# Moving the first-half expert combine into the second half's routed expert run: its staging buffers, PSUM banks, waits and load schedule

A Trainium2 kernel in raw Bass for eight cores, reviewed for correctness before it was run.

## The reference

~~~python
import numpy as np
import jax
import jax.numpy as jnp
def _softmax(x, axis=-1):
    return jax.nn.softmax(x, axis=axis)
def _gelu(x):
    return jax.nn.gelu(x, approximate=True)
def _silu(x):
    return jax.nn.silu(x)
def _sigmoid(x):
    return jax.nn.sigmoid(x)
def _layernorm(x, axis=-1, eps=1e-5):
    m = jnp.mean(x, axis=axis, keepdims=True)
    v = jnp.var(x, axis=axis, keepdims=True)
    return (x - m) / jnp.sqrt(v + eps)
def _scatter_add(tgt, idx, src, axis=0):
    return tgt.at[idx].add(src)
def _segment_sum(src, seg, n):
    return jax.ops.segment_sum(src, seg, n)
kernel_name = 'mk_sandwich_d1_jaxref_1024_5518d8'
def setup_inputs(seed: int = 0):
    np.random.seed(seed)
    _w = jnp.asarray
    def _L0_attn_setup():
        import jax, jax.numpy as jnp
        from jax import lax
        import numpy as np
        D_MODEL = 1024
        D_STATE = 16
        D_CONV = 4
        EXPAND = 2
        D_INNER = EXPAND * D_MODEL
        B, L = (2, 2048)
        key = jax.random.key(seed)
        ks = jax.random.split(key, 8)
        s = 0.02
        x = jax.random.normal(ks[0], (B, L, D_MODEL), dtype=jnp.float32)
        in_proj_w = jax.random.normal(ks[1], (D_MODEL, 2 * D_INNER), dtype=jnp.float32) * s
        conv_w = jax.random.normal(ks[2], (D_INNER, 1, D_CONV), dtype=jnp.float32) * 0.2
        conv_b = jax.random.normal(ks[3], (D_INNER,), dtype=jnp.float32) * 0.02
        x_proj_w = jax.random.normal(ks[4], (D_INNER, 2 * D_STATE + 1), dtype=jnp.float32) * s
        dt_w = jax.random.normal(ks[5], (D_INNER,), dtype=jnp.float32) * 0.1
        dt_b = jnp.full((D_INNER,), -2.0, dtype=jnp.float32)
        A_log = jnp.log(jnp.broadcast_to(jnp.arange(1, D_STATE + 1, dtype=jnp.float32), (D_INNER, D_STATE)))
        Dp = jnp.ones((D_INNER,), dtype=jnp.float32)
        out_proj_w = jax.random.normal(ks[6], (D_INNER, D_MODEL), dtype=jnp.float32) * s
        return {'x': x, 'in_proj_w': in_proj_w, 'conv_w': conv_w, 'conv_b': conv_b, 'x_proj_w': x_proj_w, 'dt_w': dt_w, 'dt_b': dt_b, 'A_log': A_log, 'D': Dp, 'out_proj_w': out_proj_w}
    _L0_attn_in = _L0_attn_setup()
    def _L0_ffn_setup():
        import jax, jax.numpy as jnp
        import numpy as np
        B, L, D = (2, 2048, 1024)
        E = 15
        H = D * 1
        K = 3
        T = 1.0
        key = jax.random.key(seed)
        ks = jax.random.split(key, 12)
        s = 0.02
        return {'x': jax.random.normal(ks[0], (B, L, D), dtype=jnp.float32), 'router_W': jax.random.normal(ks[1], (D, E), dtype=jnp.float32) * s, 'router_b': jnp.zeros((E,), dtype=jnp.float32), 'sW1': jax.random.normal(ks[2], (D, H), dtype=jnp.float32) * s, 'sb1': jnp.zeros((H,), dtype=jnp.float32), 'sW2': jax.random.normal(ks[3], (H, D), dtype=jnp.float32) * s, 'sb2': jnp.zeros((D,), dtype=jnp.float32), 'eW1': jax.random.normal(ks[4], (E, D, H), dtype=jnp.float32) * s, 'eb1': jnp.zeros((E, H), dtype=jnp.float32), 'eW2': jax.random.normal(ks[5], (E, H, D), dtype=jnp.float32) * s, 'eb2': jnp.zeros((E, D), dtype=jnp.float32)}
    _L0_ffn_in = _L0_ffn_setup()
    _d = {
        "L0_attn_x": _L0_attn_in["x"],
        "L0_attn_in_proj_w": _L0_attn_in["in_proj_w"],
        "L0_attn_conv_w": _L0_attn_in["conv_w"],
        "L0_attn_conv_b": _L0_attn_in["conv_b"],
        "L0_attn_x_proj_w": _L0_attn_in["x_proj_w"],
        "L0_attn_dt_w": _L0_attn_in["dt_w"],
        "L0_attn_dt_b": _L0_attn_in["dt_b"],
        "L0_attn_A_log": _L0_attn_in["A_log"],
        "L0_attn_D": _L0_attn_in["D"],
        "L0_attn_out_proj_w": _L0_attn_in["out_proj_w"],
        "L0_ffn_router_W": _L0_ffn_in["router_W"],
        "L0_ffn_router_b": _L0_ffn_in["router_b"],
        "L0_ffn_sW1": _L0_ffn_in["sW1"],
        "L0_ffn_sb1": _L0_ffn_in["sb1"],
        "L0_ffn_sW2": _L0_ffn_in["sW2"],
        "L0_ffn_sb2": _L0_ffn_in["sb2"],
        "L0_ffn_eW1": _L0_ffn_in["eW1"],
        "L0_ffn_eb1": _L0_ffn_in["eb1"],
        "L0_ffn_eW2": _L0_ffn_in["eW2"],
        "L0_ffn_eb2": _L0_ffn_in["eb2"],
    }
    _x0 = _d["L0_attn_x"]
    _d["L0_attn_x"] = jax.random.normal(jax.random.fold_in(jax.random.key(seed), 1), (8, 2048, 1024), dtype=_x0.dtype)
    del _x0
    return _d
def reference(L0_attn_x, L0_attn_in_proj_w, L0_attn_conv_w, L0_attn_conv_b, L0_attn_x_proj_w, L0_attn_dt_w, L0_attn_dt_b, L0_attn_A_log, L0_attn_D, L0_attn_out_proj_w, L0_ffn_router_W, L0_ffn_router_b, L0_ffn_sW1, L0_ffn_sb1, L0_ffn_sW2, L0_ffn_sb2, L0_ffn_eW1, L0_ffn_eb1, L0_ffn_eW2, L0_ffn_eb2):
    def _L0_attn_ref(x, in_proj_w, conv_w, conv_b, x_proj_w, dt_w, dt_b, A_log, D, out_proj_w):
        import jax, jax.numpy as jnp
        from jax import lax
        import numpy as np
        D_MODEL = 1024
        D_STATE = 16
        D_CONV = 4
        EXPAND = 2
        D_INNER = EXPAND * D_MODEL
        B, L = (2, 2048)
        b, l, _ = x.shape
        d_inner, d_state = A_log.shape
        d_conv = conv_w.shape[-1]
        xz = jnp.einsum('bld,de->ble', x, in_proj_w)
        x_, z = jnp.split(xz, 2, axis=-1)
        xc = jnp.transpose(x_, (0, 2, 1))
        xc = lax.conv_general_dilated(xc, conv_w, window_strides=(1,), padding=[(d_conv - 1, 0)], feature_group_count=d_inner, dimension_numbers=('NCH', 'OIH', 'NCH'))
        xc = xc + conv_b[None, :, None]
        x_ = jax.nn.silu(jnp.transpose(xc, (0, 2, 1)))
        bcd = jnp.einsum('ble,ep->blp', x_, x_proj_w)
        Bm = bcd[..., :d_state]
        C = bcd[..., d_state:2 * d_state]
        dt = jax.nn.softplus(bcd[..., -1:] * dt_w + dt_b)
        A = -jnp.exp(A_log)
        dA = jnp.exp(dt[..., None] * A)
        dBx = (dt * x_)[..., None] * Bm[:, :, None, :]
        def step(h, inp):
            dA_t, dBx_t, C_t = inp
            h = dA_t * h + dBx_t
            y_t = jnp.einsum('bdn,bn->bd', h, C_t)
            return (h, y_t)
        h0 = jnp.zeros((b, d_inner, d_state), dtype=x.dtype)
        xs = (jnp.swapaxes(dA, 0, 1), jnp.swapaxes(dBx, 0, 1), jnp.swapaxes(C, 0, 1))
        _, ys = lax.scan(step, h0, xs)
        y = jnp.swapaxes(ys, 0, 1) + x_ * D
        y = y * jax.nn.silu(z)
        return jnp.einsum('ble,ed->bld', y, out_proj_w)
    def _L0_ffn_ref(x, router_W, router_b, sW1, sb1, sW2, sb2, eW1, eb1, eW2, eb2):
        import jax, jax.numpy as jnp
        import numpy as np
        B, L, D = (2, 2048, 1024)
        E = 15
        H = D * 1
        K = 3
        T = 1.0
        b, l, d = x.shape
        n = b * l
        xt = x.reshape(n, d)
        shared = jax.nn.relu(xt @ sW1 + sb1) @ sW2 + sb2
        logits = xt @ router_W + router_b
        probs = jax.nn.softmax(logits / T, axis=-1)
        top_p, top_i = jax.lax.top_k(probs, K)
        cw = jnp.zeros((n, E), dtype=probs.dtype)
        cw = cw.at[jnp.arange(n)[:, None], top_i].set(top_p)
        h = jax.nn.relu(jnp.einsum('nd,edh->neh', xt, eW1) + eb1)
        ye = jnp.einsum('neh,ehd->ned', h, eW2) + eb2
        routed = jnp.einsum('ned,ne->nd', ye, cw)
        return (shared + routed).reshape(b, l, d)
    x = L0_attn_x
    x = x + _layernorm(_L0_attn_ref(_layernorm(x, axis=-1), L0_attn_in_proj_w, L0_attn_conv_w, L0_attn_conv_b, L0_attn_x_proj_w, L0_attn_dt_w, L0_attn_dt_b, L0_attn_A_log, L0_attn_D, L0_attn_out_proj_w), axis=-1)
    x = x + _layernorm(_L0_ffn_ref(_layernorm(x, axis=-1), L0_ffn_router_W, L0_ffn_router_b, L0_ffn_sW1, L0_ffn_sb1, L0_ffn_sW2, L0_ffn_sb2, L0_ffn_eW1, L0_ffn_eb1, L0_ffn_eW2, L0_ffn_eb2), axis=-1)
    return x
~~~

## The kernel before

This version passed the check below.

Parts that the change does not touch are left out, as marked.

~~~python
import contextlib
import numpy as np
import concourse.bass as bass
import concourse.mybir as mybir
from concourse.bass_utils import run_bass_kernel_spmd
F32 = mybir.dt.float32
F16 = mybir.dt.float16
BF16 = mybir.dt.bfloat16
I32 = mybir.dt.int32
U32 = mybir.dt.uint32
AL = mybir.AluOpType
ACT = mybir.ActivationFunctionType
AX = mybir.AxisListType
D = 1024
DI = 2048
L = 2048
NS = 16
NE = 15
NG = 16
T = 512
NQ = L // T
NB = L // 128
EPS = 1e-5
XR = 20
HB = 8
NSU = 4
NU = NSU + NE
CAP = 256
NRT = 2 * NE
SHARED = NE * CAP
LAST = 256
KC = {}
NCW = 0
# ... lines 34 to 37 left out
NFW = 728 + 3 * NRT + 6 * HB
# ... lines 39 to 45 left out
class Unit:
    def __init__(self, half, expert, part, buf, lead):
        self.half, self.expert, self.part, self.buf, self.lead = half, expert, part, buf, lead
        self.routed = expert < NE
        self.at = {}
def make_units():
    out, pieces = [], []
    def run(members, slots):
        first = len(out)
        for n, (half, expert, part, buf) in enumerate(members):
# ... lines 56 to 68 left out
        return step + 1
    def each(start, *counts):
        n = 0
        while True:
            step = start + n
            for _ in range(counts[n % len(counts)] if step < LAST + 9 else 1):
                yield step
            n = n + 1 if not LAST - 1 <= step < LAST + 8 else LAST + 9 - start
    for q in range(2):
        run([(0, 15, 2 * q, 0)], each(64 * q + 82, 2))
        run([(0, 15, 2 * q + 1, 0)], each(64 * q + 90, 1))
    run([(0, e, 0, 0) for e in range(3)], each(128 + 43, 1, 2))
    run([(1, 15, 0, 0)], each(192 + 13, 2))
    run([(1, 15, 1, 0)], each(192 + 17, 2))
    s = run([(0, e, 0, 0) for e in range(3, NE)], each(192 + 21, 3))
    s = run([(1, 15, 2, 1)], each(max(s, LAST + 9), 1))
    s = run([(1, 15, 3, 1)], each(s, 1))
    run([(1, (NE - 1 + n) % NE, 0, (0, 2, 1, 3)[n % 4]) for n in range(NE)], each(s + 8, 1))
    return out, pieces
UNITS, PIECES = make_units()
END1 = PIECES[-1][0]
def before(i):
    for k in range(i - 1, -1, -1):
        if UNITS[k].buf == UNITS[i].buf:
            return k
    return -1
def loads(i):
    return before(i) < 0 or UNITS[before(i)].expert != UNITS[i].expert
def shared(n):
    return [i for i, u in enumerate(UNITS) if not u.routed and 4 * u.half + u.part == n][0]
def routed_before(i):
    return max([k for k in range(i) if UNITS[k].routed], default=-1)
def early(i):
    return UNITS[i].at[("w1", 0)] < LAST
S14 = shared(6)
E0 = [i for i, u in enumerate(UNITS) if u.half == 1 and u.routed][0]
def comb_steps():
    out = {}
    for b in range(8):
        out[(0, b)] = UNITS[E0].at[("mT", 0)] - 8 + b
        out[(1, b)] = END1 + 5 + b
    return out
def make_plan():
    p = Plan()
    for tb in range(4):
        p.put(p.act, -1, "norm1", 0, tb)
        p.put(p.pe, -1, "lnT", 0, tb)
        p.put(p.act, -1, "ev_lnT", 0, tb)
    p.put(p.dve, -1, "diags")
    p.put(p.act, -1, "consts")
    for g in range(NG + 1):
        if g < NG:
            p.put(p.pe, -1, "xin", 0, g)
            p.put(p.act, -1, "ev_xin", 0, g)
        if g >= 1:
# ... lines 124 to 232 left out
F_KINDS = ("lnT", "xin", "conv", "zin", "xproj", "op", "x3T", "cwT")
T_KINDS = ("logit", "rank", "mT")
# ... lines 235 to 275 left out
def build_program():
# ... lines 277 to 280 left out
    def din(name, shape, dt=F32):
        return nc.dram_tensor(name, list(shape), dt, kind="ExternalInput").ap()
    def dscr(name, shape, dt):
        return nc.dram_tensor(name, list(shape), dt, kind="Internal").ap()
# ... lines 285 to 296 left out
    out_t = nc.dram_tensor("out", [L, D], F32, kind="ExternalOutput").ap()
# ... lines 298 to 309 left out
    with st:
        def sb(name, shape, dt=F32):
            return st.enter_context(nc.sbuf_tensor(name, list(shape), dt))
        def sem(name):
            return st.enter_context(nc.semaphore(name))
# ... lines 315 to 403 left out
        FB = [st.enter_context(nc.psum_tensor("ps_f%d" % i, [128, 512], F32)) for i in range(2)]
        YB = st.enter_context(nc.psum_tensor("ps_y", [128, 512], F32))
        TBK = st.enter_context(nc.psum_tensor("ps_t", [128, 512], F32))
        AB = [st.enter_context(nc.psum_tensor("ps_a%d" % i, [128, 512], F32)) for i in range(2)]
        CB = [st.enter_context(nc.psum_tensor("ps_c%d" % i, [128, 512], F32)) for i in range(2)]
# ... lines 409 to 434 left out
        block = st.enter_context(nc.Block())
        def wbuf(buf, m, piece):
            w = ((wa[:, 0, :], wa[:, 1, :]), (w_late[:, 0, :], w_late[:, 1, :]), (w_xr, w_wr), (w_zr, w_ab))[buf][m]
            return w[:, piece * 4096:(piece + 1) * 4096]
# ... lines 439 to 446 left out
        def xg(a):
            return xgu[:, a, :]
        def x3r(n):
            if n < 7:
                return x3t
            return hv[:].rearrange("p n t -> p (n t)")[:, 0:2048].bitcast(BF16).rearrange("p (k n) -> p k n", k=8)
        def usl(q, tb):
            if q < NQ - 1:
                return xgu[:, tb, :]
            return xlnT[:, 2 * tb:2 * tb + 2, :].rearrange("p a n -> p (a n)")
        def cT(h):
            room = (dg, upre)[h]
            return room[0:16].rearrange("p a n -> p (a n)")[:, 0:1024].bitcast(BF16).rearrange("p (b n) -> p b n", b=HB)
        def xc(h, b):
            if h == 0:
                return (ds[:, 0:D], ds[:, D:2 * D], zr[:, 16:20, :].rearrange("p a n -> p (a n)").bitcast(F32),
                        xr[:, 16:20, :].rearrange("p a n -> p (a n)").bitcast(F32))[b % 4]
            return (w_zr, w_ab)[b // 4][:, 2048 * (b % 4):2048 * (b % 4 + 1)].bitcast(F32)
        def cg(h, b):
            if h == 0:
                if b % 4 >= 2:
                    return w_zr[:, (b % 4 - 2) * 4096:(b % 4 - 1) * 4096]
                return (av, bv)[b % 4].rearrange("p a n t -> p (a n t)")[:, 0:4096].bitcast(BF16)
            return (wa[:, 0, :], wa[:, 1, :], w_xr, w_wr)[b // 2][:, (b % 2) * 4096:(b % 2 + 1) * 4096]
        def banks(h, b):
            return (FB, CB, AB)[b % 3]
        def fbk(task):
            return FB[od.f[task] % 2]
        XT_IX = {key: n for n, key in enumerate(od.xt)}
        XL_IX = {key: n for n, key in enumerate(od.xl)}
        X3_VAL, X2_VAL = {}, {}
        count = [0, 0]
        for n, key in enumerate(od.xl):
            count[n % 2] += key[0] == "l2"
            X3_VAL[key] = 16 * count[n % 2]
        count = [0, 0]
        for n, key in enumerate(od.xt):
            count[n % 2] += key[0] == "l2"
            X2_VAL[key] = 16 * count[n % 2]
        def last_of(ring, slot, q):
            return [k_ for m, k_ in enumerate(ring) if m % 2 == slot and k_[0] == "l2" and k_[1] <= q][-1]
# ... lines 488 to 498 left out
        def sp_prog(sy):
# ... lines 500 to 512 left out
            def load_unit(n):
                u = od.units[n]
                prev = od.units[n - 2]
                sy.wait_ge(p_f, od.f[od.unit_end[prev]] + 1)
                if prev[0] == "w" and prev[1] == 0:
                    sy.wait_ge(d_ws[n % 2], 16 * ((n - 2) // 2 + 1))
# ... lines 519 to 528 left out
            def load_dg(n):
                q, g = n // 16 + 1, n % 16
                if n >= 2:
                    sy.wait_ge(p_f, od.f[("conv", (n - 2) // 16 + 1, (n - 2) % 16)] + 1)
                sy.wait_ge(d_dgs[g % 6], 16 * (g // 6 + 1))
                sy.dma_start(dg[:, n % 2, :], scr_dg[g][:, 0:512]).then_inc(d_dg[n % 2], 16)
            def load_dd(s_):
                if s_ >= 2:
                    sy.wait_ge(p_y, 4 * (s_ - 2) + 1)
                sy.wait_ge(d_dgs[s_ % 16 % 6], 16 * (s_ % 16 // 6 + 1))
                sy.dma_start(dd[:, s_ % 2, :], scr_dg[s_ % 16][:, 512:640]).then_inc(d_dd[s_ % 2], 16)
            def store_bc(q):
                sy.wait_ge(a_bc, q + 1)
                sy.dma_start(scr_dt[q:q + 1, :], bcd[32:33, :]).then_inc(d_bcs, 16)
                sy.wait_ge(a_fev, od.f[("xproj", q)] + 1)
                sy.dma_start(scr_bc[q], bch[:]).then_inc(d_bcs, 16)
                sy.wait_ge(d_bcs, 32 * (q + 1))
# ... lines 546 to 560 left out
            def store_x2(q, tb):
                n = XT_IX[("l2", q, tb)]
                sy.wait_ge(v_x2, 4 * q + tb + 1)
                blk = 4 * q + tb
                sy.dma_start(scr_x2[blk * 128:(blk + 1) * 128, :], xt[:, n % 2, :]).then_inc(d_x2s[n % 2], 16)
# ... lines 566 to 570 left out
            def load_o3(u):
                g = (3, 11)[u]
                sy.wait_ge(p_y, 4 * (48 + g) + 1)
                sy.wait_ge(v_wdt, 48 + g + 1)
                sy.wait_ge(d_wo, 64)
                sy.dma_start(w_o3[:, u, :], scr_out[1, u]).then_inc(d_wo3[u], 16)
            def load_e(i, m, piece):
                x, k = UNITS[i], before(i)
                if k >= 0:
                    if m == 0:
                        sy.wait_ge(p_w1, 4 * k + 2 + 2 * piece)
                    else:
                        sy.wait_ge(p_c, 4 * k + 2 + 2 * piece)
                    if x.buf == 0 and early(k):
                        sy.wait_ge(d_ep[2 * m + piece], 16 * LOAD_IX[k])
                elif x.buf == 1:
                    sy.wait_ge(v_hc, LAST)
                else:
                    sy.wait_ge(p_y, LAST)
                    sy.wait_ge(p_f, od.f[("op", NQ - 1, 1, 3)] + 1)
                    if x.buf == 3:
                        sy.wait_ge(p_cb, 8)
                if x.routed:
                    sy.wait_ge(d_ce[1], 16 * 30)
                else:
                    sy.wait_ge(d_ce[0], 32)
                sy.dma_start(wbuf(x.buf, m, piece), scr_e[x.expert, m, piece]).then_inc(e_done(i, m, piece), 16)
            def store_cw(h):
                sy.wait_ge(v_cwf, 2 * h + 2)
                sy.dma_start(scr_cw[h], pr[:].rearrange("p b e -> p (b e)")).then_inc(d_cw, 16)
            def load_xc(h, b):
                for slot in range(2):
                    sy.wait_ge(d_x2s[slot], X2_VAL[last_of(od.xt, slot, 2 * h + 1)])
                if h == 0:
                    if b < 2:
                        sy.wait_ge(p_y, LAST)
                        sy.wait_ge(v_wdt, LAST // 4)
                    elif b < 4:
                        sy.wait_ge(p_y, LAST)
                        sy.wait_ge(p_f, od.f[("op", NQ - 1, 1, 3)] + 1)
                    else:
                        sy.wait_ge(d_xc[b - 4], 48)
                else:
                    last = max(i for i, u in enumerate(UNITS) if u.buf == 3)
                    if b < 4:
                        sy.wait_ge(p_w1, 4 * last + 2 * (b // 2) + 2)
                    else:
                        sy.wait_ge(p_c, 4 * last + 2 * (b // 2 - 2) + 2)
                blk = 8 * h + b
                sy.dma_start(xc(h, b), scr_x2[blk * 128:(blk + 1) * 128, :]).then_inc(d_xc[b], 16)
            def load_cg(h, b):
                if h == 0:
                    if b < 2:
                        sy.wait_ge(p_y, LAST)
                    elif b < 4:
                        sy.wait_ge(p_f, od.f[("op", NQ - 1, 1, 3)] + 1)
                    else:
                        sy.wait_ge(p_cb, b - 3)
                done = 1 + max(i for i, u in enumerate(UNITS) if u.half == h)
                for rw in range(2):
                    sy.wait_ge(d_ys[rw], 16 * done)
                if h == 1:
                    sy.wait_ge(p_c, 4 * done)
                sy.dma_start(cg(h, b), scr_y[h].rearrange("(t k) n -> t (k n)", k=4)[128 * b:128 * (b + 1), :]
                             ).then_inc(d_xc[b], 16)
            def store_out(h, b):
                blk = 8 * h + b
                sy.wait_ge(v_out, blk + 1)
                sy.dma_start(out_t[blk * 128:(blk + 1) * 128, :], xc(h, b)).then_inc(d_xc[b], 16)
            sy.dma_start(kc[:], pk_c).then_inc(d_c, 16)
            load_xt(0)
            load_xt(1)
            sy.dma_start(km[:], pk_m).then_inc(d_m, 16)
# ... lines 644 to 742 left out
            for b in range(8):
                sy.wait_ge(d_xc[b], 96)
            slow_sp(sy)
        def pool_prog(g):
            def load_first(n):
                if n >= 2:
                    g.wait_ge(p_f, od.f[od.unit_end[od.units[n - 2]]] + 1)
                    g.wait_ge(d_ws[n % 2], 16 * ((n - 2) // 2 + 1))
                g.dma_start(wr[:, n % 2, :], w_in[od.units[n][2]]).then_inc(d_wf[n % 2], 16)
            def gather(i, a):
                x = UNITS[i]
                k = routed_before(i)
                if k >= 0:
                    g.wait_ge(p_t, od.t[("mT", k, a)] + 1)
                g.wait_ge(v_x2, u_read(i))
                for slot in range(2):
                    g.wait_ge(d_x3s[slot], X3_VAL[last_of(od.xl, slot, 2 * x.half + 1)])
# ... lines 760 to 775 left out
            def load_e(i, m, piece):
# ... lines 777 to 784 left out
                else:
                    g.wait_ge(d_ce[0], 32)
                g.dma_start(wbuf(x.buf, m, piece), scr_e[x.expert, m, piece]).then_inc(e_done(i, m, piece), 16)
            def store_y(i, rw):
                x = UNITS[i]
                g.wait_ge(a_cev, 4 * i + 2 + rw + 1)
                if x.routed:
                    g.indirect_dma_start(scr_y[x.half], bass.IndirectOffsetOnAxis(sinfo[:, x.half, 2 * x.expert + rw, 2:3], 0),
# ... lines 793 to 832 left out
        def dve_prog(v):
            cnt = [0]
            def chain(inst):
                inst.then_inc(v_chain, 1)
                cnt[0] += 1
                v.wait_ge(v_chain, cnt[0])
            def stats(src, mv, done):
                v.bn_stats(bst[:, 0, :], src[:, 0:512])
                chain(v.bn_stats(bst[:, 1, :], src[:, 512:1024]))
                chain(v.bn_aggr(mv[:, 0:2], bst[:]))
                v.tensor_scalar(mv[:, 2:3], mv[:, 0:1], -1.0, None, AL.mult).then_inc(done, 1)
            def st2(q, tb):
                v.wait_ge(a_fev, od.f[("op", q, 1, tb)] + 1)
                stats(usl(q, tb), mv2[:, tb, :], v_s2)
            def x2(q, tb):
# ... lines 848 to 850 left out
                if q < NQ - 1:
                    if n >= 2:
                        v.wait_ge(a_n3, n - 1)
                    v.scalar_tensor_tensor(xt[:, x_n % 2, :], usl(q, tb), mv2[:, tb, 3:4], xt[:, x_n % 2, :],
                                           AL.mult, AL.add, accum_out=mv3[:, n % 2, 0:1]).then_inc(v_x2, 1)
                    return
                v.scalar_tensor_tensor(xt[:, x_n % 2, :], usl(q, tb), mv2[:, tb, 3:4], xt[:, x_n % 2, :],
                                       AL.mult, AL.add).then_inc(v_x2, 1)
                if q == NQ - 1:
                    v.wait_ge(v_x2, n + 1)
                    if tb == 0:
                        v.wait_ge(a_n3, n - 1)
# ... lines 863 to 865 left out
            def st4(h, b):
                n = 8 * h + b
                v.wait_ge(p_cb, n + 1)
                ps = banks(h, b)
                v.bn_stats(bst[:, 0, :], ps[0][:])
# ... lines 871 to 873 left out
            def fin(h, b):
                n = 8 * h + b
                v.wait_ge(a_n4, n + 1)
                for dh in range(2):
                    out = xc(h, b)[:, dh * 512:(dh + 1) * 512]
                    inst = v.scalar_tensor_tensor(out, banks(h, b)[dh][:], mv4[:, n % 2, 3:4], out, AL.mult, AL.add)
                inst.then_inc(v_out, 1)
            def r_max(q):
                bs = slice(4 * (q % 2), 4 * (q % 2) + 4)
# ... lines 883 to 1019 left out
        def act_prog(s):
# ... lines 1021 to 1113 left out
            def ev_conv(q, g):
                wait_f(("conv", q, g))
                if 16 * q + g >= XR:
                    s_ = 16 * q + g - XR
                    s.wait_ge(v_wdt, s_ + 1)
                    s.wait_ge(p_y, 4 * s_ + 1)
                s.activation(xr[:, xs(q, g), :], fbk(("conv", q, g))[:], ACT.Identity,
                             bias=k_conv_b[:, g:g + 1]).then_inc(a_fev, 1)
            def silux(q, b):
                s.wait_ge(a_fev, od.f[("conv", q, 4 * b + 3)] + 1)
                sl = xs(q, 4 * b)
                s.activation(xr[:, sl:sl + 4, :], xr[:, sl:sl + 4, :], ACT.Silu).then_inc(a_sx, 1)
            def ev_zin(q, g):
                wait_f(("zin", q, g))
                if (q, g) == (0, 8):
                    for m in range(6):
                        s.wait_ge(d_dgs[m], 16 * len(range(m, NG, 6)))
                s.copy(zr[:, xs(q, g), :], fbk(("zin", q, g))[:]).then_inc(a_fev, 1)
            def siluz(q, b):
                s.wait_ge(a_fev, od.f[("zin", q, 4 * b + 3)] + 1)
                sl = xs(q, 4 * b)
                s.activation(zr[:, sl:sl + 4, :], zr[:, sl:sl + 4, :], ACT.Silu).then_inc(a_sz, 1)
            def ev_xproj(q):
                wait_f(("xproj", q))
                if q >= 1:
                    s.wait_ge(d_bcs, 32 * q)
                s.copy(bcd[32:33, :], fbk(("xproj", q))[32:33, :]).then_inc(a_bc, 1)
                s.copy(bch[:], fbk(("xproj", q))[0:32, :]).then_inc(a_fev, 1)
            def ev_op(q, half, tb):
                task = ("op", q, half, tb)
                wait_f(task)
                if half == 0 and tb == 0:
# ... lines 1146 to 1149 left out
                    else:
                        s.wait_ge(a_fev, od.f[("zin", q, NG - 1)] + 1)
                dst = usl(q, tb)[:, half * 512:(half + 1) * 512]
                if q == NQ - 1:
                    s.copy(dst, fbk(task)[:]).then_inc(a_fev, 1)
                    return
                chain(s.activation(dst, fbk(task)[:], ACT.Square, scale=1.0 / 32, accum_out=mv2[:, tb, 6 + half:7 + half]))
                s.activation(dst, fbk(task)[:], ACT.Identity, accum_out=mv2[:, tb, 4 + half:5 + half]).then_inc(a_fev, 1)
            def ev_x3T(q, tb):
                task = ("x3T", q, tb)
                wait_f(task)
                n = 2 * q + tb // 2
                if n == 7:
                    s.wait_ge(v_hcp, LAST)
                    s.wait_ge(v_hc, LAST)
                elif n >= 1:
                    pq, ptb = (q, 1) if tb >= 2 else (q - 1, 3)
                    s.wait_ge(p_t, od.t[("logit", pq, ptb)] + 1)
                    s.wait_ge(p_w1, 4 * shared(n - 1) + 4)
                s.copy(x3r(n)[:, :, (tb % 2) * 128:(tb % 2 + 1) * 128],
                       fbk(task)[:].bitcast(BF16).rearrange("p (k n) -> p k n", k=8)).then_inc(a_fev, 1)
            def ev_logit(q, tb):
                s.wait_ge(p_t, od.t[("logit", q, tb)] + 1)
# ... lines 1173 to 1186 left out
            def ev_cwT(h):
                wait_f(("cwT", h))
                s.copy(cT(h), fbk(("cwT", h))[0:16, :].bitcast(BF16).rearrange("p (b n) -> p b n", b=HB)
                       ).then_inc(a_fev, 1)
            def ev_mT(i, a):
                s.wait_ge(p_t, od.t[("mT", i, a)] + 1)
                if i >= 1:
                    s.wait_ge(p_w1, 4 * i)
                s.wait_ge(v_x2, u_read(i))
                s.copy(xgT[:, :, a * 128:(a + 1) * 128],
                       TBK[:].bitcast(BF16).rearrange("p (k n) -> p k n", k=8)).then_inc(a_tev, 1)
            def relu(i, c):
# ... lines 1199 to 1202 left out
                for hb in (2 * c, 2 * c + 1):
                    inst = s.activation(hT[:, hb, :], AB[c % 2][:, (hb % 2) * 256:(hb % 2 + 1) * 256], ACT.Relu,
                                        bias=b1[:, UNITS[i].expert, hb:hb + 1])
                inst.then_inc(a_relu, 1)
            def ev_w2(i, dh, rw):
                x = UNITS[i]
# ... lines 1209 to 1213 left out
                scale = sinfo[:, x.half, 2 * x.expert + rw, 1:2].bitcast(F32) if x.routed else 1.0
                s.activation(ysc[:, rw, dh * 512:(dh + 1) * 512], CB[rw][:], ACT.Identity, scale=scale).then_inc(a_cev, 1)
            def dtexp(step):
                s_, j = step // 4, step % 4
                q, g = s_ // 16, s_ % 16
                if j == 0:
                    if g == 0:
                        s.wait_ge(d_dtr, 16 * (q + 1))
                    if s_ >= 2:
                        s.wait_ge(v_wdt, s_ - 1)
                        s.wait_ge(a_a, 4 * (s_ - 1))
                    if g == NG - 1 and q < NQ - 1:
# ... lines 1226 to 1298 left out
        def pe_prog(t):
            def f_free(task):
                f = od.f[task]
                if f >= 2:
                    t.wait_ge(a_fev, f - 1)
                return FB[f % 2]
            def t_free(task):
# ... lines 1306 to 1315 left out
            def lnT(q, tb):
# ... lines 1317 to 1319 left out
                for k in range(8):
                    inst = t.transpose(ps[:].bitcast(BF16)[:, k * 128:(k + 1) * 128],
                                       xl[:, n % 2, k * 128:(k + 1) * 128], k_eye)
                inst.then_inc(p_f, 1)
            def proj(task, q, mg, m):
                ps = f_free(task)
# ... lines 1326 to 1330 left out
                w = w.rearrange("p (m k c) -> p m k c", m=4, k=8)
                t.wait_ge(a_fev, od.f[("lnT", q, 3)] + 1)
                for k in range(8):
                    inst = t.matmul(ps[:], w[:, m, k, :], xlnT[:, k, :], start=(k == 0), stop=(k == 7))
                inst.then_inc(p_f, 1)
            def conv(q, g):
                n = 16 * q + g
# ... lines 1338 to 1341 left out
                else:
                    t.wait_ge(d_dg[n % 2], 16 * (n // 2 - 7))
                    w = dg[:, n % 2, :]
                t.wait_ge(a_fev, od.f[("xin", q, g)] + 1)
                for k in range(4):
                    inst = t.matmul(ps[:], w[:, k * 128:(k + 1) * 128], upre[:, n % 2, k:k + T],
                                    start=(k == 0), stop=(k == 3))
                inst.then_inc(p_f, 1)
            def xproj(q):
                ps = f_free(("xproj", q))
                if q == 0:
                    t.wait_ge(k_cpy, 1)
                for g in range(NG):
                    if g % 4 == 0:
                        t.wait_ge(a_sx, 4 * q + g // 4 + 1)
                    inst = t.matmul(ps[0:33, :], k_xp[:, g, :], xr[:, xs(q, g), :], start=(g == 0), stop=(g == NG - 1))
                inst.then_inc(p_f, 1)
            def op(q, half, tb):
                ps = f_free(("op", q, half, tb))
# ... lines 1361 to 1367 left out
                for g in range(NG):
                    inst = t.matmul(ps[:], zr[:, xs(q, g), tb * 128:(tb + 1) * 128], w[g // 8][:, g % 8, :],
                                    start=(g == 0), stop=(g == NG - 1))
                inst.then_inc(p_f, 1)
            def x3T(q, tb):
                ps = f_free(("x3T", q, tb))
                n = XL_IX[("l2", q, tb)]
                t.wait_ge(a_n3, 4 * q + tb + 1)
                for k in range(8):
                    inst = t.transpose(ps[:].bitcast(BF16)[:, k * 128:(k + 1) * 128],
                                       xl[:, n % 2, k * 128:(k + 1) * 128], k_eye)
                inst.then_inc(p_f, 1)
            def logit(q, tb):
                t_free(("logit", q, tb))
                t.wait_ge(a_fev, od.f[("x3T", q, tb)] + 1)
                for k in range(8):
                    t.matmul(TBK[:, 0:NE], x3r(2 * q + tb // 2)[:, k, (tb % 2) * 128:(tb % 2 + 1) * 128], k_rw[:, k, :],
                             start=(k == 0), stop=False)
                t.matmul(TBK[:, 0:NE], k_one[0:1, :], k_rb[0:1, :], start=False, stop=True).then_inc(p_t, 1)
            def rank(q):
                t_free(("rank", q))
                t.wait_ge(v_msk, q + 1)
                for b in range(4 * (q % 2), 4 * (q % 2) + 4):
                    for a in range(b):
                        t.matmul(TBK[:, b * 16:b * 16 + NE], k_one, mk[:, a, :], start=(a == 0), stop=False)
                    inst = t.matmul(TBK[:, b * 16:b * 16 + NE], k_low, mk[:, b, :], start=(b == 0), stop=True)
                if q % 2 == 1:
                    for b in range(HB):
                        inst = t.matmul(TBK[:, 128:128 + NE], k_one, mk[:, b, :], start=(b == 0), stop=(b == HB - 1))
                inst.then_inc(p_t, 1)
            def cw_T(h):
                ps = f_free(("cwT", h))
                t.wait_ge(v_cw, 2 * h + 2)
                if h == 1:
                    t.wait_ge(v_out, 8)
                for b in range(HB):
                    inst = t.transpose(ps[0:16, :].bitcast(BF16)[:, b * 128:(b + 1) * 128], cwm[:, h, b, :], k_eye)
                inst.then_inc(p_f, 1)
            def ysum(step):
                s_, j = step // 4, step % 4
                q, g = s_ // 16, s_ % 16
                if j == 0:
                    if s_ >= 1:
                        t.wait_ge(v_yf, s_)
                    t.wait_ge(d_dd[s_ % 2], 16 * (s_ // 2 + 1))
                    t.matmul(YB[:], dd[:, s_ % 2, :], xr[:, xs(q, g), :], start=True, stop=False)
                t.wait_ge(v_hc, step + 1)
                for n in range(4):
                    inst = t.matmul(YB[:], k_eyh, bv[:, step % 2, n, 2:T + 2], start=False, stop=(j == 3 and n == 3))
                inst.then_inc(p_y, 1)
            def mT(i, a):
                t_free(("mT", i, a))
                t.wait_ge(d_xg[a], 16 * RT_IX[i])
                for k in range(8):
                    inst = t.transpose(TBK[:].bitcast(BF16)[:, k * 128:(k + 1) * 128],
                                       xg(a)[:, k * 128:(k + 1) * 128], k_eye)
                inst.then_inc(p_t, 1)
            def w1(i, c):
                x = UNITS[i]
                if c % 2 == 0 and LOAD_IX[i]:
                    t.wait_ge(e_done(i, 0, c // 2), 16 * LOAD_IX[i])
                if i == E0 and c == 0:
                    t.wait_ge(v_out, 8)
                if c == 0 and x.routed:
                    t.wait_ge(a_tev, od.t[("mT", i, 1)] + 1)
                elif c == 0:
                    n = 4 * x.half + x.part
                    t.wait_ge(a_fev, od.f[("x3T", n // 2, 2 * (n % 2) + 1)] + 1)
                rows = xgT if x.routed else x3r(4 * x.half + x.part)
                if 4 * i + c >= 2:
                    t.wait_ge(a_relu, 4 * i + c - 1)
                w = wbuf(x.buf, 0, c // 2).rearrange("p (k n) -> p k n", k=8)
                for hb in (2 * c, 2 * c + 1):
                    for k in range(8):
                        inst = t.matmul(AB[c % 2][:, (hb % 2) * 256:(hb % 2 + 1) * 256],
                                        w[:, k, (hb % 4) * 128:(hb % 4 + 1) * 128], rows[:, k, :],
                                        start=(k == 0), stop=(k == 7))
                inst.then_inc(p_w1, 1)
            def w2(i, dh, rw):
                buf = UNITS[i].buf
                if rw == 0 and LOAD_IX[i]:
                    t.wait_ge(e_done(i, 1, dh), 16 * LOAD_IX[i])
                if dh == 0 and rw == 0:
                    t.wait_ge(a_relu, 4 * i + 4)
                n = 4 * i + 2 * dh + rw
                if n >= 2:
                    t.wait_ge(a_cev, n - 1)
                w = wbuf(buf, 1, dh).rearrange("p (k n) -> p k n", k=8)
                for k in range(8):
                    inst = t.matmul(CB[rw][:], hT[:, k, rw * 128:(rw + 1) * 128], w[:, k, :],
                                    start=(k == 0), stop=(k == 7))
                inst.then_inc(p_c, 1)
            def comb(h, b):
                ps = banks(h, b)
                done = E0 if h == 0 else len(UNITS)
                if b >= 3:
                    t.wait_ge(v_out, 8 * h + b - 2)
                elif ps is CB:
                    t.wait_ge(a_cev, 4 * done)
                elif ps is AB:
                    t.wait_ge(a_relu, 4 * done)
                elif h == 0:
                    t.wait_ge(a_fev, od.f[("x3T", NQ - 1, 3)] + 1)
                t.wait_ge(d_xc[b], 48 * h + 32)
                t.wait_ge(a_fev, od.f[("cwT", h)] + 1)
                for dh in range(2):
                    for k in range(4):
                        t.matmul(ps[dh][:], k_eye, cg(h, b)[:, k * D + dh * 512:k * D + (dh + 1) * 512], start=(k == 0), stop=False)
                    inst = t.matmul(ps[dh][:], cT(h)[:, b, :], k_b2[:, dh * 512:(dh + 1) * 512], start=False, stop=True)
                inst.then_inc(p_cb, 1)
            t.wait_ge(d_m, 16)
            for step in steps:
                if 1 <= step <= LAST:
                    ysum(step - 1)
                for task in plan.pe.get(step, []):
                    kind, arg = task[0], task[1:]
                    if kind == "lnT":
                        lnT(*arg)
# ... lines 1486 to 1549 left out
        def slow_pe(t):
# ... lines 1551 to 1553 left out
            with t.If_ne(flag, 0):
                t.wait_ge(v_out, 16)
                for q in range(NQ):
                    t.wait_ge(z_x, 64 * (q + 1))
# ... lines 1558 to 1590 left out
        def slow_act(s):
# ... lines 1592 to 1594 left out
            with s.If_ne(flag, 0):
                for q in range(NQ):
# ... lines 1597 to 1602 left out
                    for e in range(16):
# ... lines 1604 to 1606 left out
                        for hb in range(8):
                            s.wait_ge(z_h, 8 * n + hb + 1)
                            s.activation(z_hT[:, hb, :], AB[hb % 2][:], ACT.Relu, bias=b1[:, e, hb:hb + 1]).then_inc(z_r, 1)
                    for tb in range(4):
                        n = 4 * q + tb
# ... lines 1612 to 1623 left out
        def slow_dve(v):
# ... lines 1625 to 1631 left out
            with v.If_ne(flag, 0):
                for q in range(NQ):
                    v.wait_ge(z_cw, 16 * (q // 2 + 1))
                    for e in range(16):
                        for tb in range(4):
                            for dh in range(2):
# ... lines 1638 to 1643 left out
                                if e == 0:
                                    v.tensor_scalar(acc, CB[dh][:], cw, None, AL.mult).then_inc(z_a, 1)
                                else:
                                    v.scalar_tensor_tensor(acc, CB[dh][:], cw, acc, AL.mult, AL.add).then_inc(z_a, 1)
                    v.wait_ge(z_a, 128 * (q + 1))
                    for tb in range(4):
# ... lines 1650 to 1659 left out
                                               AL.mult, AL.add).then_inc(z_f, 1)
        MOE_AT = {}
        def put_moe(step, *task):
            MOE_AT.setdefault(step, []).append(task)
        for i, u in enumerate(UNITS):
            if loads(i) and not early(i):
                k = before(i)
                op_end = od.step[("op", NQ - 1, 1, 3)] + 1
                for m in range(2):
                    for piece in range(2):
                        if k >= 0:
                            at = UNITS[k].at[("w1", 2 * piece + 1) if m == 0 else ("w2", piece, 1)] + 1
                        elif u.buf == 1:
                            at = LAST + 1
                        else:
                            at = op_end if u.buf != 3 else comb_steps()[(0, 7)] + 1
                        if i == E0:
                            at = UNITS[S14].at[("w1", 0)] + 3
                        elif i == E0 + 1:
                            at = UNITS[S14].at[("w1", 0)] + 4
                        put_moe(at, "load", i, m, piece)
        for h in range(2):
            put_moe([s_ for s_ in plan.pool for t_ in plan.pool[s_] if t_ == ("scatter", 2 * h + 1, 0)][0], "cw", h)
        for tb in range(2, 4):
            put_moe(UNITS[S14].at[("w1", 0)] + tb - 1, "x3", NQ - 1, tb)
        last_z = [u for u in UNITS if u.buf == 3][-1]
        for (h, b), s_ in comb_steps().items():
            soon = LAST + 2 if b < 2 else UNITS[S14].at[("w1", 0)] if b < 4 else comb_steps()[(h, b - 4)] + 4
            put_moe(soon if h == 0 else last_z.at[("w2", 1, 1)] + 2, "xc", h, b)
            put_moe(soon if h == 0 else END1 + 3, "cg", h, b)
            put_moe(s_ + 3, "out", h, b)
        for step_ in MOE_AT:
            MOE_AT[step_].sort(key=lambda k_: k_[0] == "load")
        block.sync(sp_prog)
        block.gpsimd(pool_prog)
        block.scalar(act_prog)
        block.vector(dve_prog)
        block.tensor(pe_prog)
    return nc
def _layout_inputs(inputs):
    import ml_dtypes
    a = {k: np.asarray(v) for k, v in inputs.items()}
    c = np.ascontiguousarray
# ... lines 1703 to 1705 left out
    fields = {
# ... lines 1707 to 1711 left out
        "io_e": np.tile(np.arange(NE, dtype=np.float32), (128, 1)),
        "io_s": np.tile(CAP * np.arange(NE, dtype=np.float32), (128, 1)),
        "over": SHARED + np.arange(3 * HB * 128, dtype=np.float32).reshape(3 * HB, 128).T,
        "cst": np.tile(np.array([[EPS, 1.0, -0.5, 0.0]], np.float32), (128, 1)),
# ... lines 1716 to 1763 left out
~~~

## The change

The eight combine blocks of the first half used to sit in a gap before the second half's routed experts, holding all six banks and delaying E0. They are now spread six steps apart from unit `E0 + 9`. They use only the FB banks, and they stage through `xlnT`, `ds` and the spare slots 16:20 of `zr` and `xr`. With the gap gone, the routed run starts at `s + 6`, the buf-3 weights load earlier, and the `v_out >= 8` waits in `w1` and `cw_T` are dropped.

~~~diff
--- before.py
+++ after.py
@@ -82,9 +82,9 @@
     run([(1, 15, 1, 0)], each(192 + 17, 2))
     s = run([(0, e, 0, 0) for e in range(3, NE)], each(192 + 21, 3))
     s = run([(1, 15, 2, 1)], each(max(s, LAST + 9), 1))
     s = run([(1, 15, 3, 1)], each(s, 1))
-    run([(1, (NE - 1 + n) % NE, 0, (0, 2, 1, 3)[n % 4]) for n in range(NE)], each(s + 8, 1))
+    run([(1, (NE - 1 + n) % NE, 0, (0, 2, 1, 3)[n % 4]) for n in range(NE)], each(s + 6, 1))
     return out, pieces
 UNITS, PIECES = make_units()
 END1 = PIECES[-1][0]
 def before(i):
@@ -104,9 +104,9 @@
 E0 = [i for i, u in enumerate(UNITS) if u.half == 1 and u.routed][0]
 def comb_steps():
     out = {}
     for b in range(8):
-        out[(0, b)] = UNITS[E0].at[("mT", 0)] - 8 + b
+        out[(0, b)] = UNITS[E0 + 9].at[("w1", 0)] + 6 * b
         out[(1, b)] = END1 + 5 + b
     return out
 def make_plan():
     p = Plan()
@@ -458,19 +458,16 @@
             room = (dg, upre)[h]
             return room[0:16].rearrange("p a n -> p (a n)")[:, 0:1024].bitcast(BF16).rearrange("p (b n) -> p b n", b=HB)
         def xc(h, b):
             if h == 0:
-                return (ds[:, 0:D], ds[:, D:2 * D], zr[:, 16:20, :].rearrange("p a n -> p (a n)").bitcast(F32),
-                        xr[:, 16:20, :].rearrange("p a n -> p (a n)").bitcast(F32))[b % 4]
+                return (zr, xr)[b % 2][:, 16:20, :].rearrange("p a n -> p (a n)").bitcast(F32)
             return (w_zr, w_ab)[b // 4][:, 2048 * (b % 4):2048 * (b % 4 + 1)].bitcast(F32)
         def cg(h, b):
             if h == 0:
-                if b % 4 >= 2:
-                    return w_zr[:, (b % 4 - 2) * 4096:(b % 4 - 1) * 4096]
-                return (av, bv)[b % 4].rearrange("p a n t -> p (a n t)")[:, 0:4096].bitcast(BF16)
+                return xlnT[:].rearrange("p a n -> p (a n)") if b % 2 == 0 else ds[:].bitcast(BF16)
             return (wa[:, 0, :], wa[:, 1, :], w_xr, w_wr)[b // 2][:, (b % 2) * 4096:(b % 2 + 1) * 4096]
         def banks(h, b):
-            return (FB, CB, AB)[b % 3]
+            return FB if h == 0 else (FB, CB, AB)[b % 3]
         def fbk(task):
             return FB[od.f[task] % 2]
         XT_IX = {key: n for n, key in enumerate(od.xt)}
         XL_IX = {key: n for n, key in enumerate(od.xl)}
@@ -587,10 +584,8 @@
                     sy.wait_ge(v_hc, LAST)
                 else:
                     sy.wait_ge(p_y, LAST)
                     sy.wait_ge(p_f, od.f[("op", NQ - 1, 1, 3)] + 1)
-                    if x.buf == 3:
-                        sy.wait_ge(p_cb, 8)
                 if x.routed:
                     sy.wait_ge(d_ce[1], 16 * 30)
                 else:
                     sy.wait_ge(d_ce[0], 32)
@@ -603,14 +598,11 @@
                     sy.wait_ge(d_x2s[slot], X2_VAL[last_of(od.xt, slot, 2 * h + 1)])
                 if h == 0:
                     if b < 2:
                         sy.wait_ge(p_y, LAST)
-                        sy.wait_ge(v_wdt, LAST // 4)
-                    elif b < 4:
-                        sy.wait_ge(p_y, LAST)
                         sy.wait_ge(p_f, od.f[("op", NQ - 1, 1, 3)] + 1)
                     else:
-                        sy.wait_ge(d_xc[b - 4], 48)
+                        sy.wait_ge(d_xc[b - 2], 48)
                 else:
                     last = max(i for i, u in enumerate(UNITS) if u.buf == 3)
                     if b < 4:
                         sy.wait_ge(p_w1, 4 * last + 2 * (b // 2) + 2)
@@ -619,14 +611,15 @@
                 blk = 8 * h + b
                 sy.dma_start(xc(h, b), scr_x2[blk * 128:(blk + 1) * 128, :]).then_inc(d_xc[b], 16)
             def load_cg(h, b):
                 if h == 0:
-                    if b < 2:
+                    if b == 0:
+                        sy.wait_ge(v_x2, 4 * NQ)
+                    elif b == 1:
                         sy.wait_ge(p_y, LAST)
-                    elif b < 4:
-                        sy.wait_ge(p_f, od.f[("op", NQ - 1, 1, 3)] + 1)
+                        sy.wait_ge(v_wdt, LAST // 4)
                     else:
-                        sy.wait_ge(p_cb, b - 3)
+                        sy.wait_ge(p_cb, b - 1)
                 done = 1 + max(i for i, u in enumerate(UNITS) if u.half == h)
                 for rw in range(2):
                     sy.wait_ge(d_ys[rw], 16 * done)
                 if h == 1:
@@ -1397,10 +1390,8 @@
                 inst.then_inc(p_t, 1)
             def cw_T(h):
                 ps = f_free(("cwT", h))
                 t.wait_ge(v_cw, 2 * h + 2)
-                if h == 1:
-                    t.wait_ge(v_out, 8)
                 for b in range(HB):
                     inst = t.transpose(ps[0:16, :].bitcast(BF16)[:, b * 128:(b + 1) * 128], cwm[:, h, b, :], k_eye)
                 inst.then_inc(p_f, 1)
             def ysum(step):
@@ -1425,10 +1416,8 @@
             def w1(i, c):
                 x = UNITS[i]
                 if c % 2 == 0 and LOAD_IX[i]:
                     t.wait_ge(e_done(i, 0, c // 2), 16 * LOAD_IX[i])
-                if i == E0 and c == 0:
-                    t.wait_ge(v_out, 8)
                 if c == 0 and x.routed:
                     t.wait_ge(a_tev, od.t[("mT", i, 1)] + 1)
                 elif c == 0:
                     n = 4 * x.half + x.part
@@ -1458,17 +1447,21 @@
                                     start=(k == 0), stop=(k == 7))
                 inst.then_inc(p_c, 1)
             def comb(h, b):
                 ps = banks(h, b)
-                done = E0 if h == 0 else len(UNITS)
-                if b >= 3:
-                    t.wait_ge(v_out, 8 * h + b - 2)
+                if h == 0:
+                    if b == 0:
+                        t.wait_ge(a_fev, od.f[("cwT", 1)] + 1)
+                    else:
+                        t.wait_ge(v_out, b)
+                elif b >= 3:
+                    t.wait_ge(v_out, 8 + b - 2)
                 elif ps is CB:
-                    t.wait_ge(a_cev, 4 * done)
+                    t.wait_ge(a_cev, 4 * len(UNITS))
                 elif ps is AB:
-                    t.wait_ge(a_relu, 4 * done)
-                elif h == 0:
-                    t.wait_ge(a_fev, od.f[("x3T", NQ - 1, 3)] + 1)
+                    t.wait_ge(a_relu, 4 * len(UNITS))
+                else:
+                    t.wait_ge(v_out, 8)
                 t.wait_ge(d_xc[b], 48 * h + 32)
                 t.wait_ge(a_fev, od.f[("cwT", h)] + 1)
                 for dh in range(2):
                     for k in range(4):
@@ -1671,21 +1664,23 @@
                             at = UNITS[k].at[("w1", 2 * piece + 1) if m == 0 else ("w2", piece, 1)] + 1
                         elif u.buf == 1:
                             at = LAST + 1
                         else:
-                            at = op_end if u.buf != 3 else comb_steps()[(0, 7)] + 1
+                            at = op_end
                         if i == E0:
                             at = UNITS[S14].at[("w1", 0)] + 3
                         elif i == E0 + 1:
                             at = UNITS[S14].at[("w1", 0)] + 4
+                        elif i == E0 + 3:
+                            at = UNITS[S14].at[("w1", 0)] + 5
                         put_moe(at, "load", i, m, piece)
         for h in range(2):
             put_moe([s_ for s_ in plan.pool for t_ in plan.pool[s_] if t_ == ("scatter", 2 * h + 1, 0)][0], "cw", h)
         for tb in range(2, 4):
             put_moe(UNITS[S14].at[("w1", 0)] + tb - 1, "x3", NQ - 1, tb)
         last_z = [u for u in UNITS if u.buf == 3][-1]
         for (h, b), s_ in comb_steps().items():
-            soon = LAST + 2 if b < 2 else UNITS[S14].at[("w1", 0)] if b < 4 else comb_steps()[(h, b - 4)] + 4
+            soon = s_ - 10 if b < 2 else s_ - 5
             put_moe(soon if h == 0 else last_z.at[("w2", 1, 1)] + 2, "xc", h, b)
             put_moe(soon if h == 0 else END1 + 3, "cg", h, b)
             put_moe(s_ + 3, "out", h, b)
         for step_ in MOE_AT:
~~~

## The check

The check is the build for the chip, then a run in the instruction-level simulator with its race detector on. The run must end, and the outputs must be finite and agree with the reference within bounds. The ways it can end:

A. it passes
B. a data race: two accesses to the same memory (SBUF, PSUM or DRAM) that nothing orders, a PSUM bank conflict among them
C. a semaphore race: a wait that different increments can meet, or an increment or clear that is not ordered with a wait and can change what the wait sees
D. deadlock or hang: instructions wait on each other for ever, whether the build finds the cycle, the simulator stops, or the run times out
E. NaN or inf turns up in an output or on the way
F. wrong values: finite, but they differ from the reference by more than the check allows
G. a read of memory that was never written or still holds another tile's data, or an access out of bounds
H. the build refuses the kernel: no space, an operand or instruction that the hardware rules do not allow, or a check of the builder such as low-precision accumulation
I. the chip stops the program with an error

## The review, before the run

**FB banks.** `comb(0,0)` waits `a_fev` for `("cwT",1)`, and later blocks wait `v_out >= b`, so each earlier block has been evacuated. `comb(1,0)` waits `v_out >= 8`. AB and CB are no longer touched by half 0, so dropping the wait in `w1` is sound. `cwT(1)` must precede `comb(0,0)` on PE. Its placement is not shown, so a small deadlock risk remains.

**cg(0,b).** Even blocks use `xlnT` (8×512 = 4096 two-byte elements). Its last reader is `x2(3,3)`, covered by `v_x2 >= 4 * NQ`. Odd blocks use `ds`, 2048 fp32 seen as 4096 bf16, with the old waits `p_y` and `v_wdt`. Reuse waits `p_cb >= b - 1`, meaning `comb(0,b-2)` is done. Safe.

**xc(0,b).** Slots 16:20 of `zr` and `xr` lie outside the 16 slots that `w_zr` and `w_xr` appear to cover. The old code already used them beside those weights. Reuse depends on `sy.wait_ge(d_xc[b - 2], 48)`.

**Buf 3.** Half 0 no longer stages in `w_zr`, `av` or `bv`, so dropping `p_cb >= 8` is fine. `p_y` and the last `op` still cover the earlier readers.

**cT(0).** It lives in `dg` and now stays live longer. No later writer is visible.

**d_xc[b].** This is the place that deserves the least trust. Each semaphore takes three DMA increments per half: xc, cg and out. The waits `48 * h + 32` and `48` assume that every half-0 increment comes before any half-1 increment. `load_xc(1,b)` waits on `d_x2s`, `p_w1` and `p_c`, but not on `d_xc[b] >= 48` or `v_out`. Formerly half 0 finished before E0, long before those loads.

Now let W be the step of `w1(E0+9, 0)`.
- The half-0 steps are comb at W+6b, xc and cg at W+6b-5 for b ≥ 2, and out at W+6b+3.
- For b=4 these are comb 24, loads 19, out 27. For b=6 they are comb 36, loads 31, out 39. For b=7 they are comb 42, loads 37, out 45.
- The last buf-3 unit is E0+11, since n%4==3 gives 3, 7 and 11. All eight `xc(1,b)` are queued at `last_z.at[("w2", 1, 1)] + 2`.
- At eight pieces per unit this is about W+16+7+2 = W+25. At ten slots it is about W+29 to W+31. Even a pipelined layout stays short of W+45.

So SP issues `xc(1,7)` before the half-0 loads of the same block.
- `d_xc[7]` gets 16 from `xc(1,7)`, then 16 from `xc(0,7)`, then 16 from `cg(0,7)`. `comb(0,7)` waits for 32, which the two xc loads can meet while `cg(0,7)` is still writing `ds`.
- `d_xc[4]` is also ambiguous. `xc(0,6)` waits for 48 to know that `out(0,4)` has finished reading `zr[:,16:20]`. `xc(1,4)` can supply the third 16 instead. If out is issued first, the two DMAs are still unordered; the Trainium skill's "DMA: Bandwidth & Descriptors" says one queue does not fix completion order.

The totals still come to 96 and `comb(1,b)` at 80 needs all five earlier increments, so nothing hangs here. The finite result may even be right under the simulated timing. The intermediate waits are nevertheless ambiguous, and the race detector is on. A resulting data race on `ds` or `zr` is the second reading.

**Other checks.** `d_ys` thresholds are already passed by this time. SP order shows no cycle: `out(b-2)` at W+6b-9 precedes `xc(b)` at W+6b-5, and `xc(1,*)` waits only on PE work that needs combs already fed. Shapes and numerics of the combine are unchanged.

Chances: A 12%, B 16%, C 55%, D 9%, E 1%, F 3%, G 2%, H 2%, I 0%.

Forecast: C.

## The result

The version failed with a semaphore race.

~~~text
SemaphoreRace: SP (I-1056) increments semaphore 179:d_xc5 from 32 to 48 and is not ordered after PE (I-24337)'s wait for it >= 32, which can be met by SP (I-1026) (incremented it to 16), SP (I-1030) (incremented it to 32) and also by SP (I-1030) (incremented it to 32) and this update: on hardware the wait may pass after either.
~~~

## The repair

A later version passed the same check. Against the failing version:

~~~diff
--- before.py
+++ after.py
@@ -1674,19 +1674,19 @@
                             at = UNITS[S14].at[("w1", 0)] + 5
                         put_moe(at, "load", i, m, piece)
         for h in range(2):
             put_moe([s_ for s_ in plan.pool for t_ in plan.pool[s_] if t_ == ("scatter", 2 * h + 1, 0)][0], "cw", h)
         for tb in range(2, 4):
             put_moe(UNITS[S14].at[("w1", 0)] + tb - 1, "x3", NQ - 1, tb)
         last_z = [u for u in UNITS if u.buf == 3][-1]
         for (h, b), s_ in comb_steps().items():
             soon = s_ - 10 if b < 2 else s_ - 5
-            put_moe(soon if h == 0 else last_z.at[("w2", 1, 1)] + 2, "xc", h, b)
+            put_moe(soon if h == 0 else max(last_z.at[("w2", 1, 1)] + 2, comb_steps()[(0, min(b + 2, 7))] + 4), "xc", h, b)
             put_moe(soon if h == 0 else END1 + 3, "cg", h, b)
             put_moe(s_ + 3, "out", h, b)
         for step_ in MOE_AT:
             MOE_AT[step_].sort(key=lambda k_: k_[0] == "load")
         block.sync(sp_prog)
         block.gpsimd(pool_prog)
         block.scalar(act_prog)
         block.vector(dve_prog)
         block.tensor(pe_prog)
~~~

## Why

**Who holds the semaphore.** `d_xc[5]` takes six DMA increments of 16: xc, cg and out for half 0, then the same for half 1. The only PE wait for 32 on it is `t.wait_ge(d_xc[b], 48 * h + 32)` in `comb(0,5)`; `comb(1,5)` waits for 80. That wait is sound only if nothing but `xc(0,5)` and `cg(0,5)` can add to the count before both have landed.

**Which DMAs the message names.** On SP, `load_cg(0,5)` is three waits and a DMA, so I-1026 and I-1030 fit `xc(0,5)` followed by `cg(0,5)`. `load_xc(1,b)` is also three waits and a DMA, and `store_out` is one wait and a DMA. From I-1030, one store and six half-1 loads are 2 + 24 = 26 instructions, which reaches I-1056: `xc(1,5)`. With W as the step of `w1(E0+9, 0)`, that store fits `out(0,4)` at W+27. So the half-1 loads fall between W+27 and W+31. These identities are inferred from instruction counts.

**The fault.** `xc(1,5)` is issued before `out(0,5)` at W+33. `load_xc(1,b)` waits for `d_x2s`, then `p_w1` or `p_c`, and none of these follows `comb(0,5)`. The count of 32 can then come from `cg(0,5)` and `xc(1,5)`, without `xc(0,5)`, as the message says.

**Why it was sound before.** The half-0 combines stood ahead of E0, and `w1` held `if i == E0 and c == 0:` with `t.wait_ge(v_out, 8)`. The `p_w1` and `p_c` values that `load_xc(1,b)` waits for come from later units, so they implied that all half-0 combines had finished. For the waits in `comb(0,b)`, PE's own program order ahead of those units was already enough. The change moved `comb_steps` to `E0 + 9` and later, which by itself ends that order for the later blocks. The wait in `w1` could not have stayed, since PE would stand there for combines that come later in its own order (not run). The half-1 loads were left at `last_z.at[("w2", 1, 1)] + 2`.

**The repair.** The single changed line moves `xc(1,b)` to at least `comb_steps()[(0, min(b + 2, 7))] + 4`.
- Block 5 goes to W+46, after `out(0,7)` at W+45. SP runs in order, and that store waits `v_out >= 8`, which implies that `comb(0,5)` has passed its wait.
- For blocks up to 5 the `b + 2` also keeps `xc(1,b)` behind `xc(0,b+2)`. In the failing version the wait `sy.wait_ge(d_xc[b - 2], 48)` in `xc(0,6)` and `xc(0,7)` had the same kind of exposure.
- Blocks 6 and 7 also land behind `out(0,7)`.

This is a cure: real ordering through SP program order and `v_out`. It lives in step numbers, though, so another respacing could undo it. The rest of the change stayed as it was and passed, so the bank choice, the new staging buffers, the earlier buf-3 loads and the weaker `cw_T` wait caused no failure.

Adding a wait for `d_xc[b] >= 48` in `load_xc(1,b)` at the old place would hang (not run). SP would stand there for block 5 while `out(0,5)`, which supplies the third increment, comes later in SP's own order.

Not settled: whether blocks 4, 6 and 7 would have been reported too, and the exact step of the half-1 loads.

## On a chip

It can do harm on a chip: `comb(0,5)` may start, and `fin` after it may read, before `cg(0,5)` or `xc(0,5)` has fully landed. The Trainium skill's "DMA: Bandwidth & Descriptors" records stale reads on trn2 when two DMAs in flight share one semaphore, because each engine adds its own +1. No chip run of this kernel is shown, and the earlier issue of the half-0 loads may make the window narrow.

## The review in hindsight

The forecast was right. The deciding step was to list the waits of `load_xc(1,b)`, which are "not on `d_xc[b] >= 48` or `v_out`", and to set their step against the half-0 steps. Its later estimate for those loads, W+29 to W+31, fits the instruction count; its first, W+25, does not.

Two points were incomplete. The review first said "dropping the wait in `w1` is sound". That was checked for PSUM banks only. The wait could not have stayed with the combines moved, so dropping it was not the error. The review's "Formerly half 0 finished before E0" names the lost order, but it does not say that PE program order had carried it to `load_xc(1,b)` through `p_w1` and `p_c`.

It also looked for a half-1 load issued ahead of the half-0 loads, and so named block 7 for the wait of 32. The tool reported block 5, where both half-0 loads come first. A third increment that is issued later but not ordered after the wait is already enough, if it can land before one that the wait counts.

## What to carry to other kernels

Before deleting a wait or moving work on an engine, list everything that depends on that order transitively, including semaphores in other engines' programs, not only the buffer or bank the wait seems to guard. When one semaphore is counted over two phases and a change lets the phases overlap, check that each increment of the second phase is ordered after every wait of the first, or cannot land before the increments that the wait counts; being issued later is not enough. If the missing order is put back by a wait on an in-order queue, first check that the increment it needs is not issued further down the same queue.
